# A change to a kernel

A Trainium2 kernel in raw Bass. Each change is traced through the code before it is run; then its result is given, and at the end why.

## The inputs

From the reference program:

~~~python
kernel_name = 'mk_adj_preln_d2_adj_r2_3d5ef0'
~~~

The reference program's inputs, by name, type and shape:

~~~text
x: float32 [3327, 256]
adj: float32 [3327, 3327]
L0_gnn_W_sa: float32 [256, 256]
L0_gnn_a_sa: float32 [1, 512]
L0_gnn_W_gcnb: float32 [256, 256]
L0_gnn_b_gcnb: float32 [256]
L0_gnn_Wa: float32 [1, 512]
L0_gnn_ba: float32 [1]
L0_gnn_Wb: float32 [1, 512]
L0_gnn_bb: float32 [1]
L1_gnn_W_stack: float32 [2, 256, 512]
~~~

## The kernel

This version passes the check below. Parts that the changes do not touch are left out, as marked.

~~~python
from contextlib import ExitStack
import concourse.bass as bass
from concourse import mybir
F32 = mybir.dt.float32
F32R = mybir.dt.float32r
U8 = mybir.dt.uint8
ALU = mybir.AluOpType
ACT = mybir.ActivationFunctionType
AX = mybir.AxisListType.X
P = 128
N = 3327
T = (N + P - 1) // P
NP = T * P
D = 256
K = D // P
PAIRS = T // 2
LAYERS = 2
SLOPE = 0.01
EPS_LN = 1e-5
EPS_DEN = 1e-5
GX = D + 2
HX = D + 4
WC = GX + HX + 2
X_PARTS = [(0, 8), (8, 16), (16, 22), (22, T)]
UNITS = T // 2
PART_J = [(0, 16), (16, T)]
C = 512
CHUNKS = (N + C - 1) // C
WIDTH = [C] * (CHUNKS - 1) + [NP - C * (CHUNKS - 1)]
REAL = [C] * (CHUNKS - 1) + [N - C * (CHUNKS - 1)]
BODY = 2 * CHUNKS
WHT_STORES = ((PAIRS + 1) // 2, PAIRS // 2)
BACK = [(0, 7), (7, PAIRS), (PAIRS, PAIRS + 7), (PAIRS + 7, T)]
LEAD = 14
def ring(slots, last=()):
    def build(steps):
        whole = (steps - len(last)) if last else steps
        return [i % slots for i in range(whole)] + list(last)
    return build
def before(slots, i):
    n = len(slots)
    j = i - 1
    while slots[j % n] != slots[i]:
        j -= 1
    return j
STAGE = ring(6, [3])(UNITS)
WORK1 = ring(5)(UNITS)
HALF1 = ring(3, [1])(UNITS)
SBANK = ring(5)(BODY)
TBANK = ring(2)(BODY)
WORK2 = ring(5)(BODY)
HALF2 = ring(3)(BODY)
ORDER = "S0 W5 T0 S1 W6 T1 S2 S3 T2 W0 S4 T3 W1 S5 T4 W2 S6 T5 W3 T6 W4".split()
EVACUATE = {0: (1,), 1: (2, 3), 2: (4,), 3: (5,), 4: (6,)}
def two_graph_blocks(nc, xt, adjt, wx, rows, wst, out):
    ctx = ExitStack()
    with ctx:
        def sb(name, shape, dt):
            return ctx.enter_context(nc.sbuf_tensor(name, shape, dt))
        def sem(name):
            return ctx.enter_context(nc.semaphore(name))
        adj8_d = nc.dram_tensor("adj8_scratch", [PAIRS, P, T, 2 * P], U8).ap()
        whT_d = nc.dram_tensor("whT_scratch", [T, P, 2 * K * P], F32).ap()
        x1_d = nc.dram_tensor("x1_scratch", [T, P, D], F32).ap()
        X = sb("X", [P, T, D], F32)
        RA = sb("RA", [P, T, 516], F32R)
        RB = sb("RB", [P, T * 516], F32R)
        G = RB[:, :].rearrange("p (t c) -> p t c", t=T)
        WsT = RB[:, 0:2 * K * NP].rearrange("p (s k n) -> p s k n", s=2, k=K)
        ROW = sb("ROW", [P, 2, NP], F32)
        SLB = ROW[:, 0, :]
        STG = ROW[:, 1, 0:6 * C].rearrange("p (s c) -> p s c", s=6)
        WRAW0 = ROW[:, 1, 0:2 * WC].rearrange("p (k c) -> p k c", k=K)
        AROW = ROW[:, 1, 2 * WC:2 * WC + 2 * D]
        WRAW1 = ROW[:, 0, 0:K * 2 * D].rearrange("p (k c) -> p k c", k=K)
        AF = sb("AF", [P, 5, C], F32)
        HN = AF[:, 4, :].rearrange("p (h c) -> p h c", h=2)
        FR = sb("FR", [P, 9, C], F32R)
        AH, AL, RR = 0, 3, 6
        HT = [FR[:, 2 * b:2 * b + 2, :].rearrange("p s (k n) -> p s k n", k=K) for b in range(2)]
        WHS = [FR[:, 4 + 2 * b:6 + 2 * b, :].rearrange("p h (s d n) -> p h s d n", s=2, d=K) for b in range(2)]
        WSL = FR[:, 8, :].rearrange("p (s k c) -> p s k c", s=2, k=K)
        A8 = sb("A8", [P, T, 2 * P], U8)
        WX = sb("WX", [P, 2, K, WC], F32R)
        PEB = sb("PEB", [P, 2, GX], F32)
        PAB = sb("PAB", [P, 2, GX], F32)
        BIAS = sb("BIAS", [P, GX], F32)
        IDN = sb("IDN", [P, P], F32)
        MV = sb("MV", [P, T, 2], F32)
        BN = sb("BN", [P, 2, 6], F32)
        LNT = sb("LNT", [P, 6, T], F32)
        RSTD, NMR = LNT[:, 4, :], LNT[:, 5, :]
        XA = sb("XA", [P, T, 2], F32)
        SR = sb("SR", [P, T], F32)
        COL = sb("COL", [P, 48], F32)
        WV = COL[:, 0:4].rearrange("p (s k) -> p s k", s=2)
        ZZ = COL[:, 4:8].rearrange("p (h c) -> p h c", h=2)
        SG = COL[:, 8:12].rearrange("p (h c) -> p h c", h=2)
        DN = COL[:, 12:14]
        CA = COL[:, 14:16]
        MX = COL[:, 16:16 + CHUNKS]
        SM = COL[:, 24:40].rearrange("p (h c) -> p h c", h=2)
        NMX = COL[:, 40:42]
        DEN = COL[:, 42:43]
        RIN = COL[:, 43:44]
        AG = COL[:, 44:48].rearrange("p (h c) -> p h c", h=2)
        PS = ctx.enter_context(nc.psum_tensor("PS", [P, 8, C], F32))
        x_in = [sem(f"x_in{i}") for i in range(len(X_PARTS))]
        w_in = sem("w_in")
        const_in = sem("const_in")
        ident0 = sem("ident0")
        ident = sem("ident")
        stat0 = sem("stat0")
        stat = sem("stat")
        stat2 = sem("stat2")
        stat3 = sem("stat3")
        wv_step = sem("wv_step")
        w_ready = sem("w_ready")
        ln_in = sem("ln_in")
        ln_sqrt = sem("ln_sqrt")
        ln_step = sem("ln_step")
        ln_done = sem("ln_done")
        ones_set = sem("ones_set")
        hn_done = sem("hn_done")
# ... lines 125 to 169 left out
        wshi_done = sem("wshi_done")
        wslo_done = sem("wslo_done")
        wthi_done = sem("wthi_done")
        wtlo_done = sem("wtlo_done")
        whhi_done = sem("whhi_done")
        whlo_done = sem("whlo_done")
        whT_stored = [sem(f"whT_stored{b}") for b in range(2)]
        whT_full = [sem(f"whT_full{i}") for i in range(2)]
        adj8_full = [sem(f"adj8_full{i}") for i in range(2)]
        pad_zero = sem("pad_zero")
        sc_done = sem("sc_done")
        ev_done = sem("ev_done")
        max_done = sem("max_done")
        p_done = sem("p_done")
        t_done = sem("t_done")
        m_done = sem("m_done")
        ahi_done = sem("ahi_done")
        alo_done = sem("alo_done")
# ... lines 188 to 194 left out
        early_out = sem("early_out")
        late_out = sem("late_out")
# ... lines 197 to 199 left out
        def staged(pr, u):
            return pr * (16 * stage_uses[STAGE[u]]) + 16 * (STAGE[:u].count(STAGE[u]) + 1)
        @block.sync
        def _(sp):
            for b in range(2):
                sp.sem_inc(whT_stored[b], 16)
            sp.dma_start(BIAS[:, :], rows[:, 2 * D:2 * D + GX]).then_inc(const_in, 16)
            sp.dma_start(AROW, rows[:, 0:2 * D]).then_inc(w_in, 16)
            sp.dma_start(WRAW0[:, :, 0:GX + D + 2], wx).then_inc(w_in, 16)
            for i, (t0, t1) in enumerate(X_PARTS):
                sp.dma_start(X[:, t0:t1, :], xt[:, t0:t1, :]).then_inc(x_in[i], 16)
            sp.wait_ge(w_ready, 2)
            def load_unit(pr, u, first):
                b, n = before(STAGE, u), STAGE[:u].count(STAGE[u])
                if not (first and n == 0):
                    read = sp.to_reg(pr * UNITS + (LEAD + b + 1))
                    stored = sp.to_reg(pr * (16 * stage_uses[STAGE[u]]) + 16 * n)
                    sp.wait_ge(w_ready, 2)
                    sp.wait_ge(adjr_done, read)
                    sp.wait_ge(masked, read)
                    sp.wait_ge(bytes_out[STAGE[u]], stored)
                sp.dma_start(STG[:, STAGE[u], :],
                             adjt[bass.ds(pr, 1), :, 2 * u:2 * u + 2, :].rearrange("o p j i -> p (o j i)"))\
                    .then_inc(stage_full[STAGE[u]], 16)
            for u in range(UNITS):
                load_unit(0, u, True)
            with sp.Fori(1, PAIRS) as pr:
                for u in range(UNITS):
                    load_unit(pr, u, False)
            sp.wait_ge(s_done, PAIRS * UNITS)
            for i in range(6):
                sp.wait_ge(bytes_out[i], 16 * PAIRS * stage_uses[i])
            def store_whT(layer, pr, b):
                reached = sp.to_reg(layer * PAIRS + pr + (1 + LEAD))
                sp.wait_ge(w_ready, 2)
                sp.wait_ge(wtlo_done, reached)
                sp.dma_start(whT_d[bass.ds(2 * pr, 2), :, :].rearrange("t p f -> p t f"),
                             FR[:, 4 + 2 * b:6 + 2 * b, :].bitcast(F32)).then_inc(whT_stored[b], 16)
            with sp.Fori(0, LAYERS) as layer:
                reached = sp.to_reg(layer * (PAIRS * BODY) + (LEAD - CHUNKS))
                sp.wait_ge(w_ready, 2)
                sp.wait_ge(t_done, reached)
                sp.dma_start(WRAW1, wst[bass.ds(layer, 1), :, :, :].rearrange("o p k c -> p (o k) c"))\
                  .then_inc(w1_in, 16)
                with sp.Fori(0, (PAIRS - 1) // 2) as half:
                    for j in range(2):
                        store_whT(layer, half * 2 + j, j)
                store_whT(layer, PAIRS - 1, 0)
                for b in range(2):
                    reached = sp.to_reg(layer * (16 * WHT_STORES[b]) + (16 * WHT_STORES[b] + 16))
                    sp.wait_ge(w_ready, 2)
                    sp.wait_ge(whT_stored[b], reached)
                with sp.Fori(0, PAIRS) as pr:
                    for h in range(2):
                        reached = sp.to_reg(layer * (PAIRS * BODY) + pr * BODY + (LEAD + CHUNKS * (h - 1)))
                        sp.wait_ge(w_ready, 2)
                        sp.wait_ge(sc_done, reached)
                        sp.dma_start(FR[:, RR + h, :].bitcast(F32),
                                     whT_d[bass.ds(2 * pr + h, 1), :, :].rearrange("o p f -> p (o f)"))\
                          .then_inc(whT_full[h], 16)
                    for g, (j0, j1) in enumerate(PART_J):
                        reached = sp.to_reg(layer * (PAIRS * BODY) + pr * BODY
                                            + (LEAD - CHUNKS + (j1 * P + C - 1) // C))
                        sp.wait_ge(w_ready, 2)
                        sp.wait_ge(m_done, reached)
                        sp.dma_start(A8[:, j0:j1, :],
                                     adj8_d[bass.ds(pr, 1), :, j0:j1, :].rearrange("o p j i -> p (o j) i"))\
                          .then_inc(adj8_full[g], 16)
            back = ROW[:, :, :].rearrange("p h (t d) -> p (h t) d", d=D)
            for i, (t0, t1) in enumerate(BACK):
                chunks = -(-t1 * D // C) if t1 <= PAIRS else CHUNKS + -(-(t1 - PAIRS) * D // C)
                sp.wait_ge(t_done, LEAD + LAYERS * PAIRS * BODY - BODY + chunks)
                sp.dma_start(back[:, t0:t1, :], x1_d[t0:t1, :, :].rearrange("t p d -> p t d"))\
                  .then_inc(x1_back[i], 16)
            full = T - 1
            for i, (t0, t1) in enumerate(BACK):
                t1 = min(t1, full)
                sp.wait_ge((early_out, late_out)[i // 2], i % 2 + 1)
                sp.dma_start(out[t0 * P:t1 * P, :].rearrange("(t p) d -> p t d", p=P), X[:, t0:t1, :])\
                  .then_inc(out_stored, 16)
            sp.dma_start(out[full * P:N, :], X[0:N - full * P, full, :]).then_inc(out_stored, 16)
            sp.wait_ge(out_stored, 16 * len(BACK) + 16)
            sp.wait_ge(x1_stored, 16 * PAIRS)
        @block.gpsimd
        def _(pool):
            pool.sem_inc(alo_done, LEAD)
            nc.gpsimd.memset(IDN[:, :], 0.0).then_inc(ident0, 1)
            nc.gpsimd.memset(RA[:, :, D:D + 1].bitcast(F32), 1.0).then_inc(ones_set, 1)
            nc.gpsimd.memset(RA[:, :, D + 1:D + 2].bitcast(F32), 0.0).then_inc(ones_set, 1)
            pool.wait_ge(ident0, 1)
            nc.gpsimd.affine_select(out=IDN[:, :], in_=IDN[:, :], compare_op=ALU.not_equal, fill=1.0,
                                    base=0, pattern=[[-1, P]], channel_multiplier=1).then_inc(ident, 1)
            with pool.Fori(0, PAIRS) as pr:
                for u in range(UNITS):
                    s = WORK1[u]
                    reached = pool.to_reg(pr * UNITS + (LEAD + before(WORK1, u) + 1))
                    left = pool.to_reg(pr + (1 + LEAD))
                    pool.wait_ge(ident, 1)
                    if u == 0:
                        pool.wait_ge(slb_done, left)
                    if u == 4:
                        pool.wait_ge(tp_done, PAIRS + LEAD)
                    pool.wait_ge(h2lo_done, 2 * u + (2 + LEAD))
                    pool.wait_ge(lo_done, reached)
                    nc.gpsimd.tensor_tensor(
                        AF[:, s, :].rearrange("p (j i) -> p j i", j=2),
                        SLB[:, bass.ds(pr * 256, 256)].unsqueeze(1).broadcast_to([P, 2, 256]),
                        SR[:, 2 * u:2 * u + 2].unsqueeze(2).broadcast_to([P, 2, 256]),
                        ALU.add).then_inc(s_done, 1)
                    landed = pool.to_reg(staged(pr, u))
                    pool.wait_ge(ident, 1)
                    pool.wait_ge(stage_full[STAGE[u]], landed)
                    pool.wait_ge(ident, 1)
                    pool.dma_start(adj8_d[bass.ds(pr, 1), :, 2 * u:2 * u + 2, :].rearrange("o p j i -> p (o j i)"),
                                   STG[:, STAGE[u], :]).then_inc(bytes_out[STAGE[u]], 16)
            pool.wait_ge(lo_done, PAIRS * UNITS + LEAD)
            with pool.Fori(0, LAYERS) as layer:
                with pool.Fori(0, PAIRS) as pr:
                    pool.wait_ge(x_ready, layer * T + pr * 2 + 2)
                    pool.wait_ge(tp1_done, layer * PAIRS + pr + LEAD)
                    reached = pool.to_reg(layer * (PAIRS * BODY) + LEAD)
                    pool.wait_ge(ident, 1)
                    pool.wait_ge(av_done, reached)
                    nc.gpsimd.tensor_copy(HN, X[:, bass.ds(2 * pr, 2), :]).then_inc(hn1_done, 1)
                with pool.Fori(0, PAIRS) as pr:
                    for c in range(BODY):
                        w = WIDTH[c % CHUNKS]
                        pool.wait_ge(ahi_done, layer * (PAIRS * BODY) + pr * BODY + (c + 1))
                        nc.gpsimd.tensor_tensor(FR[:, AL + HALF2[c], 0:w], AF[:, WORK2[c], 0:w],
                                                FR[:, AH + HALF2[c], 0:w].bitcast(F32), ALU.subtract)\
                          .then_inc(alo_done, 1)
            back = ROW[:, :, :].rearrange("p h (t d) -> p (h t) d", d=D)
            for i, (t0, t1) in enumerate(BACK[:2]):
                pool.wait_ge(x_ready, LAYERS * T + t1)
                pool.wait_ge(x1_back[i], 16)
                nc.gpsimd.tensor_tensor(X[:, t0:t1, :], X[:, t0:t1, :], back[:, t0:t1, :], ALU.add)\
                  .then_inc(early_out, 1)
        @block.scalar
        def _(act):
            for s in (slb_done, adjr_done, e_copied):
                act.sem_inc(s, LEAD)
            act.wait_ge(ln_in, 1)
            nc.scalar.activation(LNT[:, 1, :], LNT[:, 0, :], ACT.Sqrt).then_inc(ln_sqrt, 1)
            def normalise(pr):
                act.wait_ge(tp_done, pr + LEAD)
                for h in range(2):
                    last = nc.scalar.activation(HN[:, h, :], X[:, bass.ds(2 * pr + h, 1), :].squeeze(1),
                                                ACT.Relu, scale=RSTD[:, bass.ds(2 * pr + h, 1)],
                                                bias=NMR[:, bass.ds(2 * pr + h, 1)])
                last.then_inc(hn_done, 1)
            def transposed_high(pr, b, peeled=0):
                act.wait_ge(tp_done, pr + 1 + LEAD)
                if peeled or not isinstance(pr, int):
                    act.wait_ge(h2_mm, pr * 2 - 2 + LEAD)
                nc.scalar.activation(HT[b][:, 0, :, :], PS[:, 4, :].rearrange("p (k n) -> p k n", k=K),
                                     ACT.Copy).then_inc(hthi_done, 1)
            def outputs_high(pr):
                act.wait_ge(sl_mm, pr + 1)
                nc.scalar.activation(SLB[:, bass.ds(pr * 256, 256)], PS[:, 5, 0:256], ACT.Copy)\
                  .then_inc(slb_done, 1)
                for h in range(2):
                    act.wait_ge(g_mm, pr * 2 + (h + 1))
                    nc.scalar.activation(G[:, bass.ds(2 * pr + h, 1), 0:GX].squeeze(1),
                                         PS[:, h, 0:GX], ACT.Copy).then_inc(ghi_done, 1)
                for h in range(2):
                    act.wait_ge(h2_mm, pr * 2 + (h + 1) + LEAD)
                    nc.scalar.activation(RA[:, bass.ds(2 * pr + h, 1), 0:D].squeeze(1),
                                         PS[:, 2 + h, 0:D], ACT.Copy).then_inc(h2hi_done, 1)
            act.wait_ge(ln_done, 1)
            normalise(0)
# ... lines 370 to 382 left out
            def exp1(pr, u):
                q, i = u // UNITS, u % UNITS
                s = AF[:, WORK1[i], :]
                act.wait_ge(lr_done, pr * UNITS + (u + 1))
                nc.scalar.activation(s, s, ACT.Exp, scale=-1.0).then_inc(e_done, 1)
            def high1(pr, u):
                q, i = u // UNITS, u % UNITS
                free = LEAD + q * UNITS + before(HALF1, i) + 1
                act.wait_ge(mm_done, pr * UNITS + free)
                act.wait_ge(stage_full[STAGE[i]], staged(pr + q, i))
                nc.scalar.activation(FR[:, RR + HALF1[i], :], STG[:, STAGE[i], :], ACT.Copy)\
                  .then_inc(adjr_done, 1)
                act.wait_ge(masked, pr * UNITS + (LEAD + u + 1))
                nc.scalar.activation(FR[:, AH + HALF1[i], :], AF[:, WORK1[i], :], ACT.Copy).then_inc(hi_done, 1)
            def post_copy(pr):
                for h in range(2):
                    if h == 0:
                        act.wait_ge(first_done, pr + 1)
                    else:
                        act.wait_ge(mm_done, pr * UNITS + (LEAD + UNITS))
                    nc.scalar.activation(PEB[:, h, :], PS[:, h, 0:GX], ACT.Copy).then_inc(e_copied, 1)
            def post_gates(pr):
                act.wait_ge(z_ready, pr + 1)
                nc.scalar.activation(SG, ZZ, ACT.Tanh, scale=0.5).then_inc(sg_tanh, 1)
                act.wait_ge(sg_tanh, pr + 1)
                nc.scalar.activation(SG, SG, ACT.Copy, scale=0.5, bias=0.5).then_inc(sg_ready, 1)
            def post_gated(pr):
                act.wait_ge(sg_ready, pr + 1)
                for h in range(2):
                    last = nc.scalar.activation(PAB[:, h, 0:D], PAB[:, h, 0:D], ACT.Copy, scale=SG[:, h, 1:2])
                last.then_inc(gated, 1)
            def post_sigmoid(pr):
                act.wait_ge(v_ready, pr + 1)
                nc.scalar.activation(PEB[:, :, 0:D], PEB[:, :, 0:D], ACT.Tanh, scale=0.5).then_inc(v_tanh, 1)
            def post_sigmoid2(pr):
                act.wait_ge(v_tanh, pr + 1)
                nc.scalar.activation(PEB[:, :, 0:D], PEB[:, :, 0:D], ACT.Copy, scale=0.5, bias=0.5)\
                  .then_inc(th_ready, 1)
            def post_store(pr):
                act.wait_ge(x1_ready, pr + 1)
                act.dma_start(x1_d[bass.ds(2 * pr, 2), :, :].rearrange("t p d -> p t d"),
                              X[:, bass.ds(2 * pr, 2), :]).then_inc(x1_stored, 16)
            def roots(n, t0, t1):
                act.wait_ge(ln_in, n + 1)
                nc.scalar.activation(LNT[:, 1, t0:t1], LNT[:, 0, t0:t1], ACT.Sqrt).then_inc(ln_sqrt, 1)
            def normalise2(pr):
                for t in (2 * pr, 2 * pr + 1):
                    nc.scalar.activation(X[:, t, :], X[:, t, :], ACT.Relu, scale=RSTD[:, t:t + 1],
                                         bias=NMR[:, t:t + 1]).then_inc(x_ready, 1)
            def units_act(pr, post, more, final=False):
                for u in range(UNITS):
                    if u + 2 < UNITS or more:
                        exp1(pr, u + 2)
                    if post and u == 0:
                        post_copy(pr - 1)
                    if u + 1 < UNITS or more:
                        high1(pr, u + 1)
                    if post and u == 1:
                        post_gates(pr - 1)
                    if post and u == 2:
                        post_gated(pr - 1)
                    if post and u == 4:
                        post_sigmoid(pr - 1)
                    if post and u == 5:
                        post_sigmoid2(pr - 1)
                    if post and u == 7:
                        post_store(pr - 1)
                    if final and u == 7:
                        roots(1, 0, T - 2)
                    if final and u == 9:
                        act.wait_ge(ln_done, 2)
                        act.wait_ge(x1_stored, 16 * (PAIRS - 1))
                    if final and u >= 9:
                        normalise2(u - 9)
            exp1(0, 0)
            exp1(0, 1)
            outputs_high(PAIRS - 1)
            high1(0, 0)
            units_act(0, False, True)
            with act.Fori(1, PAIRS - 1) as pr:
                units_act(pr, True, True)
            units_act(PAIRS - 1, True, False, True)
            post_copy(PAIRS - 1)
            normalise2(4)
            normalise2(5)
            post_gates(PAIRS - 1)
            post_gated(PAIRS - 1)
            normalise2(6)
            normalise2(7)
            post_sigmoid(PAIRS - 1)
            normalise2(8)
            post_sigmoid2(PAIRS - 1)
            for pr in range(9, PAIRS - 1):
                normalise2(pr)
            post_store(PAIRS - 1)
            roots(2, T - 2, T)
            act.wait_ge(ln_done, 3)
            act.wait_ge(x1_stored, 16 * PAIRS)
            normalise2(PAIRS - 1)
            def transposed_high2(base, pr, b):
                act.wait_ge(tp1_done, base + (pr + 1) + LEAD)
                if not isinstance(pr, int):
                    act.wait_ge(wh_mm, base + (pr - 1) + LEAD)
                nc.scalar.activation(HT[b][:, 0, :, :], PS[:, 7, :].rearrange("p (k n) -> p k n", k=K),
                                     ACT.Copy).then_inc(hthi1_done, 1)
            def outputs_high2(base, layer, pr, b):
                act.wait_ge(ws_mm, base + (pr + 1))
                nc.scalar.activation(WsT[:, 0, :, bass.ds(pr * 256, 256)],
                                     PS[:, 0, :].rearrange("p (k n) -> p k n", k=K), ACT.Copy)\
                  .then_inc(wshi_done, 1)
                act.wait_ge(wt_mm, base + (pr + 1))
                act.wait_ge(whT_stored[b], layer * (16 * WHT_STORES[b]) + (pr - b) * 8 + 16)
                nc.scalar.activation(WHS[b][:, :, 0, :, :],
                                     PS[:, 1, :].rearrange("p (d h n) -> p h d n", d=K, h=2), ACT.Copy)\
                  .then_inc(wthi_done, 1)
                act.wait_ge(wh_mm, base + (pr + 1) + LEAD)
                nc.scalar.activation(RA[:, bass.ds(2 * pr, 2), 0:D],
                                     PS[:, 2, :].rearrange("p (h c) -> p h c", h=2), ACT.Copy)\
                  .then_inc(whhi_done, 1)
            def exps(tile, h, parts):
                if parts[0] == 0:
                    act.wait_ge(max_done, tile + 1)
                for c in parts:
                    r = ROW[:, h, c * C:c * C + REAL[c]]
                    nc.scalar.activation(r, r, ACT.Exp, bias=NMX[:, h:h + 1], accum_out=SM[:, h, c:c + 1])\
                      .then_inc(p_done, 1)
            def high2(chunks, c):
                w, s = WIDTH[c % CHUNKS], HALF2[c]
                act.wait_ge(m_done, chunks + (LEAD + c + 1))
                act.wait_ge(av_done, chunks + (LEAD + before(HALF2, c) + 1))
                nc.scalar.activation(FR[:, AH + s, 0:w], AF[:, WORK2[c], 0:w], ACT.Copy).then_inc(ahi_done, 1)
            def right_part(chunks, tile, h):
                act.wait_ge(av_done, chunks + (LEAD + CHUNKS * (h + 1)))
                act.wait_ge(rin_done, tile + (h + 1))
                nc.scalar.activation(PEB[:, h % 2, 0:D], PS[:, 7, D:2 * D], ACT.Copy, scale=RIN)\
                  .then_inc(right_done, 1)
            def steps_act(chunks, tile, first, last):
                for h in range(2):
                    for k in range(CHUNKS):
                        high2(chunks, h * CHUNKS + k)
                        if k == 0 and not (first and h == 0):
                            right_part(chunks, tile, h - 1)
                        if k >= CHUNKS - 3 and not (last and h == 1):
                            exps(tile + (h + 1), 1 - h, ((0, 1), (2, 3), (4, 5, 6))[k - (CHUNKS - 3)])
            with act.Fori(0, LAYERS) as layer:
                base = layer * PAIRS
                act.wait_ge(av_done, layer * (PAIRS * BODY) + LEAD)
                transposed_high2(base, 0, 0)
                with act.Fori(0, (PAIRS - 1) // 2) as half:
# ... lines 532 to 542 left out
                right_part(chunks0 + (PAIRS - 1) * BODY, tile0 + (T - 2), 1)
        @block.vector
        def _(dve):
            for s in (glo_done, h2lo_done, masked, lo_done, a_copied, wslo_done, wtlo_done, whlo_done,
                      ev_done, m_done, o_read):
                dve.sem_inc(s, LEAD)
            dve.wait_ge(w_in, 32)
            for side in range(2):
                nc.vector.tensor_tensor(PEB[:, :, 0:D] if side == 0 else PAB[:, :, 0:D],
                                        WRAW0[:, :, GX:GX + D],
                                        AROW[:, side * D:(side + 1) * D].unsqueeze(1).broadcast_to([P, K, D]),
                                        ALU.mult).then_inc(wv_step, 1)
            dve.wait_ge(wv_step, 2)
            nc.vector.reduce_sum(WV[:, 0, :], PEB[:, :, 0:D], AX).then_inc(wv_step, 1)
            nc.vector.reduce_sum(WV[:, 1, :], PAB[:, :, 0:D], AX).then_inc(wv_step, 1)
            dve.wait_ge(wv_step, 4)
            nc.vector.tensor_copy(WRAW0[:, :, GX + D + 2:GX + D + 3], WV[:, 1, :].unsqueeze(2)).then_inc(wv_step, 1)
            nc.vector.memset(WRAW0[:, :, GX + D + 3:WC], 0.0).then_inc(wv_step, 1)
            nc.vector.tensor_copy(WSL[:, 0, :, :], WV[:, 0, :].unsqueeze(2).broadcast_to([P, K, P]))\
              .then_inc(wv_step, 1)
            dve.wait_ge(wv_step, 7)
            nc.vector.tensor_copy(WX[:, 0, :, :], WRAW0).then_inc(wv_step, 1)
            nc.vector.tensor_tensor(WSL[:, 1, :, :], WV[:, 0, :].unsqueeze(2).broadcast_to([P, K, P]),
                                    WSL[:, 0, :, :].bitcast(F32), ALU.subtract).then_inc(w_ready, 1)
            dve.wait_ge(wv_step, 8)
            nc.vector.tensor_tensor(WX[:, 1, :, :], WRAW0, WX[:, 0, :, :].bitcast(F32), ALU.subtract)\
              .then_inc(w_ready, 1)
            def statistics(pr, count):
                for h in range(2):
                    last = nc.vector.bn_stats(BN[:, h, :], X[:, bass.ds(2 * pr + h, 1), :].squeeze(1))
                last.then_inc(stat, 1)
                reached = dve.to_reg(count + 1)
                dve.wait_ge(w_ready, 2)
                dve.wait_ge(stat, reached)
                for h in range(2):
                    last = nc.vector.bn_aggr(AG[:, h, :], BN[:, h, :])
                last.then_inc(stat2, 1)
                dve.wait_ge(stat2, count + 1)
                nc.vector.tensor_copy(MV[:, bass.ds(2 * pr, 2), :], AG).then_inc(stat3, 1)
                reached = dve.to_reg(count + 1)
                dve.wait_ge(w_ready, 2)
                dve.wait_ge(stat3, reached)
            def aggregate(i):
                dve.wait_ge(stat0, min(2 * i + 2, 2 * len(X_PARTS) - 1) if i else 2)
                for t in range(*X_PARTS[i]):
                    last = nc.vector.bn_aggr(MV[:, t, :], bn0[:, t, :])
                last.then_inc(stat0, 1)
            def variances(n, t0, t1):
                nc.vector.tensor_scalar(LNT[:, 0, t0:t1], MV[:, t0:t1, 1], EPS_LN, None, ALU.add)\
                  .then_inc(ln_in, 1)
            def scales(n, t0, t1):
                v, sq, r, t, rstd, nmr = (LNT[:, i, t0:t1] for i in range(6))
                step = n * 6
                dve.wait_ge(ln_sqrt, n + 1)
                nc.vector.reciprocal(r, sq).then_inc(ln_step, 1)
                dve.wait_ge(ln_step, step + 1)
                nc.vector.tensor_tensor(t, v, r, ALU.mult).then_inc(ln_step, 1)
                dve.wait_ge(ln_step, step + 2)
                nc.vector.tensor_tensor(t, t, sq, ALU.add).then_inc(ln_step, 1)
                dve.wait_ge(ln_step, step + 3)
                nc.vector.tensor_scalar(t, t, 0.5, None, ALU.mult).then_inc(ln_step, 1)
                dve.wait_ge(ln_step, step + 4)
                nc.vector.reciprocal(rstd, t).then_inc(ln_step, 1)
                dve.wait_ge(ln_step, step + 5)
                nc.vector.tensor_tensor(nmr, MV[:, t0:t1, 0], rstd, ALU.mult).then_inc(ln_step, 1)
                dve.wait_ge(ln_step, step + 6)
                nc.vector.tensor_scalar(nmr, nmr, -1.0, None, ALU.mult).then_inc(ln_done, 1)
            bn0 = PAB[:, :, :].rearrange("p h c -> p (h c)")[:, 0:6 * T].rearrange("p (t c) -> p t c", t=T)
            for i, (t0, t1) in enumerate(X_PARTS):
                dve.wait_ge(x_in[i], 16)
                for t in range(t0, t1):
                    last = nc.vector.bn_stats(bn0[:, t, :], X[:, t, :])
                last.then_inc(stat0, 1)
                if i > 0:
                    aggregate(i - 1)
            aggregate(len(X_PARTS) - 1)
            dve.wait_ge(stat0, 2 * len(X_PARTS))
            variances(0, 0, T)
            scales(0, 0, T)
            def transposed_low(pr, b):
                dve.wait_ge(hthi_done, pr + 1)
                nc.vector.tensor_tensor(HT[b][:, 1, :, :], PS[:, 4, :].rearrange("p (k n) -> p k n", k=K),
                                        HT[b][:, 0, :, :].bitcast(F32), ALU.subtract).then_inc(htlo_done, 1)
            def outputs_low(pr):
                for h in range(2):
                    g = G[:, bass.ds(2 * pr + h, 1), :].squeeze(1)
                    dve.wait_ge(ghi_done, pr * 2 + (h + 1))
                    nc.vector.tensor_tensor(g[:, GX:2 * GX], PS[:, h, 0:GX], g[:, 0:GX].bitcast(F32),
                                            ALU.subtract).then_inc(glo_done, 1)
                for h in range(2):
                    ra = RA[:, bass.ds(2 * pr + h, 1), :].squeeze(1)
# ... lines 634 to 636 left out
                    nc.vector.tensor_tensor(ra[:, GX:GX + D], PS[:, 2 + h, 0:D], ra[:, 0:D].bitcast(F32),
                                            ALU.subtract).then_inc(h2lo_done, 1)
            transposed_low(0, 0)
            with dve.Fori(0, (PAIRS - 1) // 2) as half:
# ... lines 641 to 644 left out
            def leaky1(pr, u):
                s = AF[:, WORK1[u % UNITS], :]
                dve.wait_ge(s_done, pr * UNITS + (u + 1))
                nc.vector.scalar_tensor_tensor(s, s, SLOPE, s, ALU.mult, ALU.max).then_inc(lr_done, 1)
            def mask1(pr, u):
                q, i = u // UNITS, u % UNITS
                s = AF[:, WORK1[i], :]
                dve.wait_ge(e_done, pr * UNITS + (u + 1))
                dve.wait_ge(stage_full[STAGE[i]], staged(pr + q, i))
                nc.vector.tensor_tensor(s, s, STG[:, STAGE[i], :], ALU.mult).then_inc(masked, 1)
            def low1(pr, u):
                dve.wait_ge(hi_done, pr * UNITS + (u + 1))
                nc.vector.tensor_tensor(FR[:, AL + HALF1[u], :], AF[:, WORK1[u], :],
                                        FR[:, AH + HALF1[u], :].bitcast(F32), ALU.subtract).then_inc(lo_done, 1)
# ... lines 659 to 683 left out
            def post_x1(pr):
                x = X[:, bass.ds(2 * pr, 2), :]
                dve.wait_ge(th_ready, pr + 1)
                nc.vector.tensor_tensor(x, PEB[:, :, 0:D], x, ALU.add).then_inc(x1_ready, 1)
                reached = dve.to_reg(pr + 1)
                dve.wait_ge(w_ready, 2)
                dve.wait_ge(x1_ready, reached)
                statistics(pr, pr)
# ... lines 692 to 722 left out
            def transposed_low2(base, pr, b):
                dve.wait_ge(hthi1_done, base + (pr + 1))
                nc.vector.tensor_tensor(HT[b][:, 1, :, :], PS[:, 7, :].rearrange("p (k n) -> p k n", k=K),
                                        HT[b][:, 0, :, :].bitcast(F32), ALU.subtract).then_inc(htlo1_done, 1)
# ... lines 727 to 743 left out
            def evacuate(chunks, tile, c):
                h, k = c // CHUNKS, c % CHUNKS
                if k == 0:
                    dve.wait_ge(t_done, chunks + (LEAD + (h - 1) * CHUNKS))
                dve.wait_ge(sc_done, chunks + (LEAD + c + 1))
                nc.vector.tensor_scalar(ROW[:, h % 2, k * C:k * C + REAL[k]], PS[:, SBANK[c % BODY], 0:REAL[k]],
                                        1.0, None, ALU.mult, ALU.max, accum_out=MX[:, k:k + 1])\
                  .then_inc(ev_done, 1)
            def maximum(chunks, tile, h):
                dve.wait_ge(ev_done, chunks + (LEAD + (h + 1) * CHUNKS))
                nc.vector.reduce_max(NMX[:, h % 2:h % 2 + 1], MX, AX, negate=True).then_inc(max_done, 1)
                reached = dve.to_reg(tile + (h + 1))
                dve.wait_ge(w_ready, 2)
                dve.wait_ge(max_done, reached)
# ... lines 758 to 768 left out
            def row_sum(chunks, tile, h):
                dve.wait_ge(p_done, chunks + (h + 1) * CHUNKS)
                nc.vector.reduce_sum(DEN, SM[:, h % 2, 0:CHUNKS], AX).then_inc(sum_step, 1)
                dve.wait_ge(sum_step, tile + (h + 1))
                nc.vector.reciprocal(RIN, DEN).then_inc(rin_done, 1)
            def sums_out(tile, h):
                dve.wait_ge(right_done, tile + (h + 1))
                nc.vector.scalar_tensor_tensor(PAB[:, h % 2, 0:D], PS[:, 7, 0:D], RIN, PEB[:, h % 2, 0:D],
                                               ALU.mult, ALU.add).then_inc(o_read, 1)
            def residual(tile, h, x):
                dve.wait_ge(o_read, tile + (h + 1) + LEAD)
                nc.vector.tensor_tensor(PAB[:, h % 2, 0:D], PAB[:, h % 2, 0:D], x, ALU.add).then_inc(res_done, 1)
                dve.wait_ge(res_done, tile + (h + 1))
                nc.vector.scalar_tensor_tensor(x, PAB[:, h % 2, 0:D], SLOPE, PAB[:, h % 2, 0:D], ALU.mult, ALU.max)\
                  .then_inc(x_ready, 1)
# ... lines 784 to 835 left out
        def _(pe):
            for s in (tp_done, h2_mm, mm_done, tp1_done, wh_mm, sc_done, t_done, av_done):
                pe.sem_inc(s, LEAD)
            def product3(out, stationary, moving, n0=None):
                passes = [(0, 0), (0, 1), (1, 0)]
                for k in range(K):
                    for i, (a, b) in enumerate(passes):
                        last = nc.tensor.matmul(out, stationary(a, k), moving(b, k),
                                                start=(k == 0 and i == 0), stop=(k == K - 1 and i == 2))
                return last
            def transpose_pair(bank):
                for k in range(K):
                    for h in range(2):
                        last = nc.tensor.transpose(PS[:, bank, (2 * k + h) * P:(2 * k + h + 1) * P],
                                                   HN[:, h, k * P:(k + 1) * P], IDN[:, :])
                return last
            def transpose0(pr):
                pe.wait_ge(hn_done, pr + 1)
                transpose_pair(4).then_inc(tp_done, 1)
# ... lines 855 to 904 left out
            def transpose2(base, pr):
                pe.wait_ge(hn1_done, base + (pr + 1))
                transpose_pair(7).then_inc(tp1_done, 1)
# ... lines 908 to 926 left out
            def scores(chunks, tile, c):
                h, k = c // CHUNKS % 2, c % CHUNKS
                if k == 0:
                    pe.wait_ge(whT_full[h], (tile + (c // CHUNKS - h) + 2) * 8)
                pe.wait_ge(ev_done, chunks + (LEAD + c - c % BODY + before(SBANK, c % BODY) + 1))
                wht = FR[:, RR + h, :].rearrange("p (s d n) -> p s d n", s=2, d=K)
                product3(PS[:, SBANK[c % BODY], 0:WIDTH[k]], lambda a, d: wht[:, a, d, :],
                         lambda b, d: WsT[:, b, d, k * C:k * C + WIDTH[k]]).then_inc(sc_done, 1)
            def transposes(chunks, c):
                h, k = c // CHUNKS, c % CHUNKS
                pe.wait_ge(p_done, chunks + (c + 1))
                pe.wait_ge(m_done, chunks + (LEAD + before(TBANK, c) + 1))
                for b in range(WIDTH[k] // P):
                    last = nc.tensor.transpose(PS[:, 5 + TBANK[c], b * P:(b + 1) * P],
                                               ROW[:, h, k * C + b * P:k * C + (b + 1) * P], IDN[:, :])
                last.then_inc(t_done, 1)
# ... lines 943 to 950 left out
                    hi, lo = (FR[:, r + HALF2[i], b * P:(b + 1) * P] for r in (AH, AL))
                    nc.tensor.matmul(PS[:, 7, :], hi, RA[:, j, 0:2 * D], start=(j == 0), stop=False)
                    last = nc.tensor.matmul(PS[:, 7, 0:D], lo, RA[:, j, 0:D], start=False, stop=(j == T - 1))
                last.then_inc(av_done, 1)
            def steps_pe(chunks, tile, first, last):
                for h in range(2):
                    for step in ORDER:
                        kind, k = step[0], int(step[1])
                        if kind == "S" and not (last and h == 1):
                            scores(chunks, tile, (h + 1) * CHUNKS + k)
                        if kind == "T":
                            transposes(chunks, h * CHUNKS + k)
                        if kind == "W" and k < CHUNKS - 2:
                            weigh(chunks, tile, h * CHUNKS + k)
                        if kind == "W" and k >= CHUNKS - 2 and not (first and h == 0):
                            weigh(chunks, tile, (h - 1) * CHUNKS + k)
# ... lines 967 to 992 left out
def kernel(x, adj, L0_gnn_W_sa, L0_gnn_a_sa, L0_gnn_W_gcnb, L0_gnn_b_gcnb, L0_gnn_Wa, L0_gnn_ba,
# ... lines 994 to 1014 left out
    args = [nc.dram_tensor(n, a.shape, mybir.dt.from_np(a.dtype), kind="ExternalInput").ap()
            for n, a in arrays.items()]
    out = nc.dram_tensor("out", (N, D), F32, kind="ExternalOutput").ap()
# ... lines 1018 to 1021 left out
~~~

## The check

Each version is built for the chip and then run in the instruction-level simulator with its race detector on. The run must end, and the outputs must be finite and agree with the reference within bounds. A version can fail by a data race, a semaphore race, a deadlock, NaN or inf, wrong values, a read of memory that it has not written, or a refusal by the build. The simulator fills memory that was never written with NaN and refuses most reads of bytes that still belong to an earlier tile. The race detector takes semaphore waits and drains, with what follows from them, as order. Queue order serves between TensorE's matmuls and transposes, except in the row-tile case below; on another engine it does not order a compute instruction's write after an earlier compute instruction's read, whatever the distance. It also counts as data races, when nothing orders them, two engines on one PSUM bank and 32-partition quadrant, reads included; two matmuls from different row tiles of one tiling mode into one bank and quadrant; and two Pool instructions in which different Q7 cores both read or both write the same 16 partitions, the cores being counted from each operand's start partition. A wait on an engine's compute instruction covers its earlier compute instructions. Most reads of SBUF or PSUM bytes last written under another tensor's name are refused, padding included.

## Change 1, to the kernel above

~~~diff
--- before.py
+++ after.py
@@ -29,8 +29,7 @@
 WIDTH = [C] * (CHUNKS - 1) + [NP - C * (CHUNKS - 1)]
 REAL = [C] * (CHUNKS - 1) + [N - C * (CHUNKS - 1)]
 BODY = 2 * CHUNKS
-WHT_STORES = ((PAIRS + 1) // 2, PAIRS // 2)
-BACK = [(0, 7), (7, PAIRS), (PAIRS, PAIRS + 7), (PAIRS + 7, T)]
+BACK = [(0, 7), (7, PAIRS), (PAIRS, PAIRS + 6), (PAIRS + 6, T - 2), (T - 2, T)]
 LEAD = 14
 def ring(slots, last=()):
     def build(steps):
@@ -74,6 +73,7 @@
         AROW = ROW[:, 1, 2 * WC:2 * WC + 2 * D]
         WRAW1 = ROW[:, 0, 0:K * 2 * D].rearrange("p (k c) -> p k c", k=K)
         AF = sb("AF", [P, 5, C], F32)
+        WPROD = AF[:, 0, :].rearrange("p (k c) -> p k c", k=K)
         HN = AF[:, 4, :].rearrange("p (h c) -> p h c", h=2)
         FR = sb("FR", [P, 9, C], F32R)
         AH, AL, RR = 0, 3, 6
@@ -114,7 +114,9 @@
         stat = sem("stat")
         stat2 = sem("stat2")
         stat3 = sem("stat3")
+        wv_mult = sem("wv_mult")
         wv_step = sem("wv_step")
+        wx_high = sem("wx_high")
         w_ready = sem("w_ready")
         ln_in = sem("ln_in")
         ln_sqrt = sem("ln_sqrt")
@@ -173,6 +175,7 @@
         wtlo_done = sem("wtlo_done")
         whhi_done = sem("whhi_done")
         whlo_done = sem("whlo_done")
+        whT_last = sem("whT_last")
         whT_stored = [sem(f"whT_stored{b}") for b in range(2)]
         whT_full = [sem(f"whT_full{i}") for i in range(2)]
         adj8_full = [sem(f"adj8_full{i}") for i in range(2)]
@@ -229,12 +232,28 @@
             sp.wait_ge(s_done, PAIRS * UNITS)
             for i in range(6):
                 sp.wait_ge(bytes_out[i], 16 * PAIRS * stage_uses[i])
-            def store_whT(layer, pr, b):
+            def load_pair(layer, pr):
+                for h in range(2):
+                    reached = sp.to_reg(layer * (PAIRS * BODY) + pr * BODY + (LEAD + CHUNKS * (h - 1)))
+                    sp.wait_ge(w_ready, 2)
+                    sp.wait_ge(sc_done, reached)
+                    sp.dma_start(FR[:, RR + h, :].bitcast(F32),
+                                 whT_d[bass.ds(2 * pr + h, 1), :, :].rearrange("o p f -> p (o f)"))\
+                      .then_inc(whT_full[h], 16)
+                for g, (j0, j1) in enumerate(PART_J):
+                    reached = sp.to_reg(layer * (PAIRS * BODY) + pr * BODY
+                                        + (LEAD - CHUNKS + (j1 * P + C - 1) // C))
+                    sp.wait_ge(w_ready, 2)
+                    sp.wait_ge(m_done, reached)
+                    sp.dma_start(A8[:, j0:j1, :],
+                                 adj8_d[bass.ds(pr, 1), :, j0:j1, :].rearrange("o p j i -> p (o j) i"))\
+                      .then_inc(adj8_full[g], 16)
+            def store_whT(layer, pr, b, stored):
                 reached = sp.to_reg(layer * PAIRS + pr + (1 + LEAD))
                 sp.wait_ge(w_ready, 2)
                 sp.wait_ge(wtlo_done, reached)
                 sp.dma_start(whT_d[bass.ds(2 * pr, 2), :, :].rearrange("t p f -> p t f"),
-                             FR[:, 4 + 2 * b:6 + 2 * b, :].bitcast(F32)).then_inc(whT_stored[b], 16)
+                             FR[:, 4 + 2 * b:6 + 2 * b, :].bitcast(F32)).then_inc(stored, 16)
             with sp.Fori(0, LAYERS) as layer:
                 reached = sp.to_reg(layer * (PAIRS * BODY) + (LEAD - CHUNKS))
                 sp.wait_ge(w_ready, 2)
@@ -243,28 +262,18 @@
                   .then_inc(w1_in, 16)
                 with sp.Fori(0, (PAIRS - 1) // 2) as half:
                     for j in range(2):
-                        store_whT(layer, half * 2 + j, j)
-                store_whT(layer, PAIRS - 1, 0)
+                        store_whT(layer, half * 2 + j, j, whT_stored[j])
                 for b in range(2):
-                    reached = sp.to_reg(layer * (16 * WHT_STORES[b]) + (16 * WHT_STORES[b] + 16))
+                    reached = sp.to_reg(layer * (8 * (PAIRS - 1)) + (8 * (PAIRS - 1) + 16))
                     sp.wait_ge(w_ready, 2)
                     sp.wait_ge(whT_stored[b], reached)
-                with sp.Fori(0, PAIRS) as pr:
-                    for h in range(2):
-                        reached = sp.to_reg(layer * (PAIRS * BODY) + pr * BODY + (LEAD + CHUNKS * (h - 1)))
-                        sp.wait_ge(w_ready, 2)
-                        sp.wait_ge(sc_done, reached)
-                        sp.dma_start(FR[:, RR + h, :].bitcast(F32),
-                                     whT_d[bass.ds(2 * pr + h, 1), :, :].rearrange("o p f -> p (o f)"))\
-                          .then_inc(whT_full[h], 16)
-                    for g, (j0, j1) in enumerate(PART_J):
-                        reached = sp.to_reg(layer * (PAIRS * BODY) + pr * BODY
-                                            + (LEAD - CHUNKS + (j1 * P + C - 1) // C))
-                        sp.wait_ge(w_ready, 2)
-                        sp.wait_ge(m_done, reached)
-                        sp.dma_start(A8[:, j0:j1, :],
-                                     adj8_d[bass.ds(pr, 1), :, j0:j1, :].rearrange("o p j i -> p (o j) i"))\
-                          .then_inc(adj8_full[g], 16)
+                load_pair(layer, 0)
+                store_whT(layer, PAIRS - 1, 0, whT_last)
+                reached = sp.to_reg(layer * 16 + 16)
+                sp.wait_ge(w_ready, 2)
+                sp.wait_ge(whT_last, reached)
+                with sp.Fori(1, PAIRS) as pr:
+                    load_pair(layer, pr)
             back = ROW[:, :, :].rearrange("p h (t d) -> p (h t) d", d=D)
             for i, (t0, t1) in enumerate(BACK):
                 chunks = -(-t1 * D // C) if t1 <= PAIRS else CHUNKS + -(-(t1 - PAIRS) * D // C)
@@ -274,7 +283,7 @@
             full = T - 1
             for i, (t0, t1) in enumerate(BACK):
                 t1 = min(t1, full)
-                sp.wait_ge((early_out, late_out)[i // 2], i % 2 + 1)
+                sp.wait_ge(early_out if i < 2 else late_out, i + 1 if i < 2 else i - 1)
                 sp.dma_start(out[t0 * P:t1 * P, :].rearrange("(t p) d -> p t d", p=P), X[:, t0:t1, :])\
                   .then_inc(out_stored, 16)
             sp.dma_start(out[full * P:N, :], X[0:N - full * P, full, :]).then_inc(out_stored, 16)
@@ -289,6 +298,14 @@
             pool.wait_ge(ident0, 1)
             nc.gpsimd.affine_select(out=IDN[:, :], in_=IDN[:, :], compare_op=ALU.not_equal, fill=1.0,
                                     base=0, pattern=[[-1, P]], channel_multiplier=1).then_inc(ident, 1)
+            pool.wait_ge(w_in, 32)
+            for side, product in enumerate((PEB[:, :, 0:D], WPROD)):
+                nc.gpsimd.tensor_tensor(product, WRAW0[:, :, GX:GX + D],
+                                        AROW[:, side * D:(side + 1) * D].unsqueeze(1).broadcast_to([P, K, D]),
+                                        ALU.mult).then_inc(wv_mult, 1)
+            pool.wait_ge(wx_high, 1)
+            nc.gpsimd.tensor_tensor(WX[:, 1, :, :], WRAW0, WX[:, 0, :, :].bitcast(F32), ALU.subtract)\
+              .then_inc(w_ready, 1)
             with pool.Fori(0, PAIRS) as pr:
                 for u in range(UNITS):
                     s = WORK1[u]
@@ -321,6 +338,9 @@
                     pool.wait_ge(ident, 1)
                     pool.wait_ge(av_done, reached)
                     nc.gpsimd.tensor_copy(HN, X[:, bass.ds(2 * pr, 2), :]).then_inc(hn1_done, 1)
+                stored = pool.to_reg(layer * 16 + 16)
+                pool.wait_ge(ident, 1)
+                pool.wait_ge(whT_last, stored)
                 with pool.Fori(0, PAIRS) as pr:
                     for c in range(BODY):
                         w = WIDTH[c % CHUNKS]
@@ -338,8 +358,12 @@
         def _(act):
             for s in (slb_done, adjr_done, e_copied):
                 act.sem_inc(s, LEAD)
-            act.wait_ge(ln_in, 1)
-            nc.scalar.activation(LNT[:, 1, :], LNT[:, 0, :], ACT.Sqrt).then_inc(ln_sqrt, 1)
+            def roots(n, t0, t1):
+                act.wait_ge(ln_in, n + 1)
+                nc.scalar.activation(LNT[:, 1, t0:t1], LNT[:, 0, t0:t1], ACT.Sqrt).then_inc(ln_sqrt, 1)
+            act.wait_ge(wv_step, 4)
+            nc.scalar.activation(WX[:, 0, :, :], WRAW0, ACT.Copy).then_inc(wx_high, 1)
+            roots(0, 0, T)
             def normalise(pr):
                 act.wait_ge(tp_done, pr + LEAD)
                 for h in range(2):
@@ -422,9 +446,6 @@
                 act.wait_ge(x1_ready, pr + 1)
                 act.dma_start(x1_d[bass.ds(2 * pr, 2), :, :].rearrange("t p d -> p t d"),
                               X[:, bass.ds(2 * pr, 2), :]).then_inc(x1_stored, 16)
-            def roots(n, t0, t1):
-                act.wait_ge(ln_in, n + 1)
-                nc.scalar.activation(LNT[:, 1, t0:t1], LNT[:, 0, t0:t1], ACT.Sqrt).then_inc(ln_sqrt, 1)
             def normalise2(pr):
                 for t in (2 * pr, 2 * pr + 1):
                     nc.scalar.activation(X[:, t, :], X[:, t, :], ACT.Relu, scale=RSTD[:, t:t + 1],
@@ -453,7 +474,8 @@
                         act.wait_ge(ln_done, 2)
                         act.wait_ge(x1_stored, 16 * (PAIRS - 1))
                     if final and u >= 9:
-                        normalise2(u - 9)
+                        for n in ((0,), (1,), (2, 3), (4, 5, 6))[u - 9]:
+                            normalise2(n)
             exp1(0, 0)
             exp1(0, 1)
             outputs_high(PAIRS - 1)
@@ -463,14 +485,11 @@
                 units_act(pr, True, True)
             units_act(PAIRS - 1, True, False, True)
             post_copy(PAIRS - 1)
-            normalise2(4)
-            normalise2(5)
+            normalise2(7)
             post_gates(PAIRS - 1)
             post_gated(PAIRS - 1)
-            normalise2(6)
-            normalise2(7)
+            normalise2(8)
             post_sigmoid(PAIRS - 1)
-            normalise2(8)
             post_sigmoid2(PAIRS - 1)
             for pr in range(9, PAIRS - 1):
                 normalise2(pr)
@@ -491,7 +510,7 @@
                                      PS[:, 0, :].rearrange("p (k n) -> p k n", k=K), ACT.Copy)\
                   .then_inc(wshi_done, 1)
                 act.wait_ge(wt_mm, base + (pr + 1))
-                act.wait_ge(whT_stored[b], layer * (16 * WHT_STORES[b]) + (pr - b) * 8 + 16)
+                act.wait_ge(whT_stored[b], layer * (8 * (PAIRS - 1)) + (pr - b) * 8 + 16)
                 nc.scalar.activation(WHS[b][:, :, 0, :, :],
                                      PS[:, 1, :].rearrange("p (d h n) -> p h d n", d=K, h=2), ACT.Copy)\
                   .then_inc(wthi_done, 1)
@@ -546,27 +565,6 @@
             for s in (glo_done, h2lo_done, masked, lo_done, a_copied, wslo_done, wtlo_done, whlo_done,
                       ev_done, m_done, o_read):
                 dve.sem_inc(s, LEAD)
-            dve.wait_ge(w_in, 32)
-            for side in range(2):
-                nc.vector.tensor_tensor(PEB[:, :, 0:D] if side == 0 else PAB[:, :, 0:D],
-                                        WRAW0[:, :, GX:GX + D],
-                                        AROW[:, side * D:(side + 1) * D].unsqueeze(1).broadcast_to([P, K, D]),
-                                        ALU.mult).then_inc(wv_step, 1)
-            dve.wait_ge(wv_step, 2)
-            nc.vector.reduce_sum(WV[:, 0, :], PEB[:, :, 0:D], AX).then_inc(wv_step, 1)
-            nc.vector.reduce_sum(WV[:, 1, :], PAB[:, :, 0:D], AX).then_inc(wv_step, 1)
-            dve.wait_ge(wv_step, 4)
-            nc.vector.tensor_copy(WRAW0[:, :, GX + D + 2:GX + D + 3], WV[:, 1, :].unsqueeze(2)).then_inc(wv_step, 1)
-            nc.vector.memset(WRAW0[:, :, GX + D + 3:WC], 0.0).then_inc(wv_step, 1)
-            nc.vector.tensor_copy(WSL[:, 0, :, :], WV[:, 0, :].unsqueeze(2).broadcast_to([P, K, P]))\
-              .then_inc(wv_step, 1)
-            dve.wait_ge(wv_step, 7)
-            nc.vector.tensor_copy(WX[:, 0, :, :], WRAW0).then_inc(wv_step, 1)
-            nc.vector.tensor_tensor(WSL[:, 1, :, :], WV[:, 0, :].unsqueeze(2).broadcast_to([P, K, P]),
-                                    WSL[:, 0, :, :].bitcast(F32), ALU.subtract).then_inc(w_ready, 1)
-            dve.wait_ge(wv_step, 8)
-            nc.vector.tensor_tensor(WX[:, 1, :, :], WRAW0, WX[:, 0, :, :].bitcast(F32), ALU.subtract)\
-              .then_inc(w_ready, 1)
             def statistics(pr, count):
                 for h in range(2):
                     last = nc.vector.bn_stats(BN[:, h, :], X[:, bass.ds(2 * pr + h, 1), :].squeeze(1))
@@ -607,6 +605,19 @@
                 nc.vector.tensor_tensor(nmr, MV[:, t0:t1, 0], rstd, ALU.mult).then_inc(ln_step, 1)
                 dve.wait_ge(ln_step, step + 6)
                 nc.vector.tensor_scalar(nmr, nmr, -1.0, None, ALU.mult).then_inc(ln_done, 1)
+            def weight_columns():
+                dve.wait_ge(wv_mult, 2)
+                nc.vector.reduce_sum(WV[:, 0, :], PEB[:, :, 0:D], AX).then_inc(wv_step, 1)
+                nc.vector.reduce_sum(WV[:, 1, :], WPROD, AX).then_inc(wv_step, 1)
+                dve.wait_ge(wv_step, 2)
+                nc.vector.tensor_copy(WRAW0[:, :, GX + D + 2:GX + D + 3], WV[:, 1, :].unsqueeze(2))\
+                  .then_inc(wv_step, 1)
+                nc.vector.memset(WRAW0[:, :, GX + D + 3:WC], 0.0).then_inc(wv_step, 1)
+                nc.vector.tensor_copy(WSL[:, 0, :, :], WV[:, 0, :].unsqueeze(2).broadcast_to([P, K, P]))\
+                  .then_inc(wv_step, 1)
+                dve.wait_ge(wv_step, 5)
+                nc.vector.tensor_tensor(WSL[:, 1, :, :], WV[:, 0, :].unsqueeze(2).broadcast_to([P, K, P]),
+                                        WSL[:, 0, :, :].bitcast(F32), ALU.subtract).then_inc(w_ready, 1)
             bn0 = PAB[:, :, :].rearrange("p h c -> p (h c)")[:, 0:6 * T].rearrange("p (t c) -> p t c", t=T)
             for i, (t0, t1) in enumerate(X_PARTS):
                 dve.wait_ge(x_in[i], 16)
@@ -615,6 +626,8 @@
                 last.then_inc(stat0, 1)
                 if i > 0:
                     aggregate(i - 1)
+                else:
+                    weight_columns()
             aggregate(len(X_PARTS) - 1)
             dve.wait_ge(stat0, 2 * len(X_PARTS))
             variances(0, 0, T)
@@ -954,7 +967,7 @@
                 last.then_inc(av_done, 1)
             def steps_pe(chunks, tile, first, last):
                 for h in range(2):
-                    for step in ORDER:
+                    for step in (ORDER):
                         kind, k = step[0], int(step[1])
                         if kind == "S" and not (last and h == 1):
                             scores(chunks, tile, (h + 1) * CHUNKS + k)
~~~

### Trace

1. The diff, in order.
 - `WHT_STORES` goes; `BACK` becomes five parts.
 - `WPROD` is a view of AF slot 0.
 - New semaphores: `wv_mult`, `wx_high`, `whT_last`.
 - SP: `load_pair` is a function; pair 0 loads before the last `store_whT`, which now counts on `whT_last`.
 - SP output waits are re-indexed for five parts.
 - Pool: two products (PEB, WPROD), the `WX[:, 1]` subtract, and a `whT_last` wait per layer.
 - ACT: `WX[:, 0]` copy, `roots` moved up, `normalise2` regrouped, `whT_stored` count changed.
 - DVE: weight block moved into `weight_columns`, after the first X part.
 - `(ORDER)` only gains parentheses.

2. Constants: T = 26, PAIRS = UNITS = 13, CHUNKS = 7, BODY = 14, D = 256, GX = 258, WC = 520. WPROD is 512 columns as 2 x 256, which fits the product shape [P, 2, 256].

3. Startup chain. Pool waits `w_in` 32 and increments `wv_mult` to 2. DVE waits `x_in[0]`, then `wv_mult` 2; `wv_step` goes 1, 2 (sums), 3, 4 (columns 516 and 517:520 of WRAW0), 5 (WSL high). ACT waits 4, so both tail writes have completed. WRAW0 columns 0:516 come by DMA, under `w_in`, which Pool's wait carries to DVE and ACT. All 520 columns are written before ACT and Pool read them. Could the chain loop? Pool waits `wx_high` from ACT, ACT waits DVE, DVE waits only Pool's earlier products. No cycle.

4. `w_ready` now takes one increment from DVE and one from Pool. Could a wait for 1 be met by the wrong one? Every printed wait asks for 2, the full total. `products0` is left out, so any wait of its own is not seen.

5. Are WRAW0 and AROW free when SP loads STG over them? STG covers ROW[:,1,0:3072]. The readers are Pool's products and subtract, and ACT's copy. Pool's `w_ready` increment sits on the subtract, issued after `pool.wait_ge(wx_high, 1)`, so it covers ACT. DVE's WRAW0 writes precede `dve.wait_ge(wv_step, 5)`. SP's `sp.wait_ge(w_ready, 2)` closes this.

6. WPROD and PEB reuse. Pool writes AF slot 0 again at u = 0. Pool has waited `wx_high`, ACT waited `wv_step` 4, and DVE waited 2 before producing 3: the reduce of WPROD has completed. PEB is next written by ACT in `post_copy`, behind the same `wv_step` wait. bn0 lies in PAB, no longer shared with a product, so `weight_columns` between the statistics touches none of it.

7. `stat0` by hand: part 0 gives 1; part 1 gives 2, aggregate(0) waits 2 and gives 3; then 4, 5, 6, 7; the last aggregate waits min(8, 7) = 7 and gives 8; the final wait is 8. Unchanged.

8. Engine legality. Pool's new operands are all SBUF, starting at partition 0, so each Q7 core keeps its own 16 partitions. ACT writes F32R by Copy, as `high1` does. No PSUM operand reaches Pool, which the Trainium skill's PSUM page forbids.

9. `whT_stored` counts. Start 16; six stores per buffer per layer add 96 = 8 * 12. ACT for pair 2, b = 0, waits 32: the store of pair 0. Pair 12 waits 96 + 16 = 112: the store of pair 10. SP waits layer*96 + 112. Layer 1, pair 0 waits 112, which says nothing about the store of pair 12 in layer 0. Is WHS[0] still being read then? ACT enters layer 1 on `av_done` 182 + 14, which needs scores of pairs 1 to 12, hence `whT_full`, hence loads issued after `sp.wait_ge(whT_last, reached)`. Ordered.

10. `load_pair(layer, 0)` overwrites FR 6 and 7, which are WHS[1]. Pair 11's store has completed: `whT_stored[1]` is at 112. The previous layer's readers are covered by `sc_done` 189 and 196 in layer 1. `whT_d` rows 0 and 1 were stored under `whT_stored[0]`. A8 waits `m_done` 193 and 196 in layer 1; the count at the end of layer 0 is 196, so the earlier position cannot stall the pair 12 store.

11. The store of pair 12 reads FR 4 and 5 while phase two can begin. AL + HALF2 is FR 3, 4, 5, written by Pool; ACT writes only FR 0 to 2. Pool's `pool.wait_ge(whT_last, stored)`, 16 then 32, comes before those writes. The store's own waits are `w_ready` and `wtlo_done`, and the `sc_done` and `m_done` counts of the loads ahead of it are met by LEAD in layer 0 and by the end of layer 0 in layer 1, so nothing cycles. The DMA page of the Trainium skill says the full increment means the data has landed, and 16 per layer is full, with no second DMA in flight on that semaphore.

12. Pair 0's `whT_full` formerly implied `wtlo_done` of pair 12. Now scores could start while ACT and DVE still read banks 0 and 1 or write WsT columns 3072:3328. Does `scores` guard that? Its printed waits are `whT_full` and `ev_done`; `ev_done` is met by LEAD on the first trip (bank 2: 14 - 2 + 1 = 13).

13. Bank 2 tells something. Score chunk 2 goes to bank 2, which ACT and DVE read for `whhi_done` and `whlo_done` of pair 12. `store_whT` waited only `wtlo_done`, so the old chain apparently did not cover that read either; the passing kernel then needs a separate PE wait, probably on `whlo_done`, in the left-out lines before the first scores. Such a wait would cover the earlier DVE work on banks 0 and 1 and WsT if `outputs_low2` keeps the order ws, wt, wh. Those lines are left out; the printed ones show no failure. This remains the main risk.

14. Final parts. Load counts are 4, 7, 10, 13, 14. For t1 = 24 the last column is 11*256 = 2816, inside the six transposed chunks of 512. Output waits are early 1, 2 and late 1, 2, 3. The last slice is (24, 25), then the 127-row tile; DMAs number 6, and the wait is 16*5 + 16 = 96. The late adds and the `x1_back` list are left out; whether they run over `BACK` is unseen, though Pool's `BACK[:2]` follows the constant.

15. `normalise2` order: u = 9 gives 0, then 1, then 2 and 3, then 4 to 6, then 7, 8, 9 to 11, 12. Each pair occurs once, ascending, so `x_ready` counts still name the same tiles. `ln_done` 2 and `x1_stored` 192 cover pairs 0 to 11 before any is overwritten.

16. Weighing: no printed line fails. The riskiest new access is Pool's write of FR 4 and 5 beside the late store, closed by the `whT_last` wait. What stays open is the unseen PE wait before the first scores and the unseen late adds. The forecast is a pass.

Verdict before the run: it passes the check (chance of passing: 80 in 100).

### Result

The version passed the check.

## Why change 1 passed

A near version failed with a data race:

~~~text
RaceCondition: Single-core race (core 0)
WRITE(FR) without proper synchronization with prior op READ(FR) that updates whT_last to 16, but this WRITE only waited on whT_last >= 0. The prior op is SDMA packets on HWDGE queue of SP (qSPDynamicHW) engines 0,1,2,3,4,5,6,7,8,9,10,11,12,13,14,15 (#193 on engine 0).
Prior Instruction I-385 :  SP DMACopy wait:S[wtlo_done]>=R[SP_tmp_381] out=[dt.float32@whT_scratch_set+1572864:[[512, 128], [65536, 2], [1, 512]]] in=[dt.float32@FR_set+2048:[[4608, 128], [512, 2], [1, 512]]] queue=qSPDynamicHW mode=Copy oob_is_err=True cce_op=AluOpType.bypass single_packet=False ant_dge_precooked=True  update:S[whT_last]+=16
[cut]
~~~

From that version to this one (the hunks that bear on the fault; 14 others are left out):

~~~diff
--- before.py
+++ after.py
@@ -329,4 +339,7 @@
                     pool.wait_ge(av_done, reached)
                     nc.gpsimd.tensor_copy(HN, X[:, bass.ds(2 * pr, 2), :]).then_inc(hn1_done, 1)
+                stored = pool.to_reg(layer * 16 + 16)
+                pool.wait_ge(ident, 1)
+                pool.wait_ge(whT_last, stored)
                 with pool.Fori(0, PAIRS) as pr:
                     for c in range(BODY):
~~~

The change loads pair 0 before it issues `store_whT(layer, PAIRS - 1, 0, whT_last)`. Formerly `whT_full` for pair 0 implied that every `whT_d` store had landed, because SP waited on `whT_stored` first. Now scores, exponentials and `ahi_done` can advance while the last store still reads FR 4 and 5. Pool's low halves go to `AL + HALF2[c]`, which is FR 3, 4, 5, so its trip c = 1 writes FR 4. SP's own `sp.wait_ge(whT_last, reached)` holds only the loads from pair 1 on.

The order comes from `pool.wait_ge(whT_last, stored)`, 16 in layer 0 and 32 in layer 1. The Trainium skill's DMA page states that only the full increment means all data has landed.

The near version lacks those three Pool lines. Its message names I-385: a read of `FR_set+2048` (4 x 512 elements, so slots 4 and 5) into `whT_scratch_set+1572864` (24 x 65536, so pair 12). The later write "only waited on whT_last >= 0". The excerpt does not name the writer; likely it is Pool's `nc.gpsimd.tensor_tensor(FR[:, AL + HALF2[c], 0:w], ...)`. The deciding rule, that a compute engine's write over a DMA's source must be ordered behind that DMA's completion, comes from the message.

On a chip. No chip run of this version is shown, and a pass in the simulator leaves that open.

The trace in hindsight. Step 11 decided it: it put the late store beside Pool's writes to FR 3, 4, 5 and closed the pair with the `whT_last` wait at 16, then 32. Steps 12 and 13 found that pair 0's loads no longer imply `wtlo_done`. Step 13 then rested on left-out lines and a guess about a separate PE wait; the pass shows that the simulator found that access ordered, but does not show by which line. Step 4's doubt about `products0` and step 14's about the late adds are settled for the simulator likewise.

To carry over. When a store is moved behind loads whose completion used to imply it, find every later writer of the store's source slots, on each engine, and check that each is ordered behind that store's full count, by its own wait or by what follows from other waits, unless it is a DMA whose writes follow the store's reads within the same rings.
